# Loading and forming the layer-0 pair products in two column parts, with per-part semaphores, an earlier second pair load in the prologue and a shorter PE warm-up

A Trainium2 kernel in raw Bass, reviewed for correctness before it was run.

## The reference

~~~python
import numpy as np
import jax
import jax.numpy as jnp
def _softmax(x, axis=-1):
    return jax.nn.softmax(x, axis=axis)
def _gelu(x):
    return jax.nn.gelu(x, approximate=True)
def _silu(x):
    return jax.nn.silu(x)
def _sigmoid(x):
    return jax.nn.sigmoid(x)
def _layernorm(x, axis=-1, eps=1e-05):
    m = jnp.mean(x, axis=axis, keepdims=True)
    v = jnp.var(x, axis=axis, keepdims=True)
    return (x - m) / jnp.sqrt(v + eps)
def _scatter_add(tgt, idx, src, axis=0):
    return tgt.at[idx].add(src)
def _segment_sum(src, seg, n):
    return jax.ops.segment_sum(src, seg, n)
kernel_name = 'mk_dlrm_tower_d1_rec_r8_7601f8'
def setup_inputs(seed: int=0):
    np.random.seed(seed)
    _w = jnp.asarray
    def _rec_inputs():
        import jax
        import jax.numpy as jnp
        _tk = jax.random.key(seed)
        dense_ctx = jax.random.normal(jax.random.fold_in(_tk, 190), (1024, 16), jnp.float32)
        ids = jnp.stack([jax.random.randint(jax.random.fold_in(_tk, 200 + f), (1024,), 0, v, jnp.int32) for f, v in enumerate([12500, 12500, 125000, 125000, 125000, 1000, 1250, 12500, 1000, 125000, 1250, 12500, 1250, 12500, 125000, 12500, 125000, 1000, 125000, 1250, 125000, 1000, 12500, 125000, 12500, 1000, 12500, 1000, 1250, 12500, 12500, 1000, 1250, 1250, 125000, 1250, 125000, 1250, 125000])], axis=1)
        tbl_0 = 0.05 * jax.random.normal(jax.random.fold_in(_tk, 500 + 0), (12500, 16), jnp.float32)
        tbl_1 = 0.05 * jax.random.normal(jax.random.fold_in(_tk, 500 + 1), (12500, 16), jnp.float32)
        tbl_2 = 0.05 * jax.random.normal(jax.random.fold_in(_tk, 500 + 2), (125000, 16), jnp.float32)
        tbl_3 = 0.05 * jax.random.normal(jax.random.fold_in(_tk, 500 + 3), (125000, 16), jnp.float32)
        tbl_4 = 0.05 * jax.random.normal(jax.random.fold_in(_tk, 500 + 4), (125000, 16), jnp.float32)
        tbl_5 = 0.05 * jax.random.normal(jax.random.fold_in(_tk, 500 + 5), (1000, 16), jnp.float32)
        tbl_6 = 0.05 * jax.random.normal(jax.random.fold_in(_tk, 500 + 6), (1250, 16), jnp.float32)
        tbl_7 = 0.05 * jax.random.normal(jax.random.fold_in(_tk, 500 + 7), (12500, 16), jnp.float32)
        tbl_8 = 0.05 * jax.random.normal(jax.random.fold_in(_tk, 500 + 8), (1000, 16), jnp.float32)
        tbl_9 = 0.05 * jax.random.normal(jax.random.fold_in(_tk, 500 + 9), (125000, 16), jnp.float32)
        tbl_10 = 0.05 * jax.random.normal(jax.random.fold_in(_tk, 500 + 10), (1250, 16), jnp.float32)
        tbl_11 = 0.05 * jax.random.normal(jax.random.fold_in(_tk, 500 + 11), (12500, 16), jnp.float32)
        tbl_12 = 0.05 * jax.random.normal(jax.random.fold_in(_tk, 500 + 12), (1250, 16), jnp.float32)
        tbl_13 = 0.05 * jax.random.normal(jax.random.fold_in(_tk, 500 + 13), (12500, 16), jnp.float32)
        tbl_14 = 0.05 * jax.random.normal(jax.random.fold_in(_tk, 500 + 14), (125000, 16), jnp.float32)
        tbl_15 = 0.05 * jax.random.normal(jax.random.fold_in(_tk, 500 + 15), (12500, 16), jnp.float32)
        tbl_16 = 0.05 * jax.random.normal(jax.random.fold_in(_tk, 500 + 16), (125000, 16), jnp.float32)
        tbl_17 = 0.05 * jax.random.normal(jax.random.fold_in(_tk, 500 + 17), (1000, 16), jnp.float32)
        tbl_18 = 0.05 * jax.random.normal(jax.random.fold_in(_tk, 500 + 18), (125000, 16), jnp.float32)
        tbl_19 = 0.05 * jax.random.normal(jax.random.fold_in(_tk, 500 + 19), (1250, 16), jnp.float32)
        tbl_20 = 0.05 * jax.random.normal(jax.random.fold_in(_tk, 500 + 20), (125000, 16), jnp.float32)
        tbl_21 = 0.05 * jax.random.normal(jax.random.fold_in(_tk, 500 + 21), (1000, 16), jnp.float32)
        tbl_22 = 0.05 * jax.random.normal(jax.random.fold_in(_tk, 500 + 22), (12500, 16), jnp.float32)
        tbl_23 = 0.05 * jax.random.normal(jax.random.fold_in(_tk, 500 + 23), (125000, 16), jnp.float32)
        tbl_24 = 0.05 * jax.random.normal(jax.random.fold_in(_tk, 500 + 24), (12500, 16), jnp.float32)
        tbl_25 = 0.05 * jax.random.normal(jax.random.fold_in(_tk, 500 + 25), (1000, 16), jnp.float32)
        tbl_26 = 0.05 * jax.random.normal(jax.random.fold_in(_tk, 500 + 26), (12500, 16), jnp.float32)
        tbl_27 = 0.05 * jax.random.normal(jax.random.fold_in(_tk, 500 + 27), (1000, 16), jnp.float32)
        tbl_28 = 0.05 * jax.random.normal(jax.random.fold_in(_tk, 500 + 28), (1250, 16), jnp.float32)
        tbl_29 = 0.05 * jax.random.normal(jax.random.fold_in(_tk, 500 + 29), (12500, 16), jnp.float32)
        tbl_30 = 0.05 * jax.random.normal(jax.random.fold_in(_tk, 500 + 30), (12500, 16), jnp.float32)
        tbl_31 = 0.05 * jax.random.normal(jax.random.fold_in(_tk, 500 + 31), (1000, 16), jnp.float32)
        tbl_32 = 0.05 * jax.random.normal(jax.random.fold_in(_tk, 500 + 32), (1250, 16), jnp.float32)
        tbl_33 = 0.05 * jax.random.normal(jax.random.fold_in(_tk, 500 + 33), (1250, 16), jnp.float32)
        tbl_34 = 0.05 * jax.random.normal(jax.random.fold_in(_tk, 500 + 34), (125000, 16), jnp.float32)
        tbl_35 = 0.05 * jax.random.normal(jax.random.fold_in(_tk, 500 + 35), (1250, 16), jnp.float32)
        tbl_36 = 0.05 * jax.random.normal(jax.random.fold_in(_tk, 500 + 36), (125000, 16), jnp.float32)
        tbl_37 = 0.05 * jax.random.normal(jax.random.fold_in(_tk, 500 + 37), (1250, 16), jnp.float32)
        tbl_38 = 0.05 * jax.random.normal(jax.random.fold_in(_tk, 500 + 38), (125000, 16), jnp.float32)
        _rk = jax.random.fold_in(_tk, 7)
        W_top1 = 0.0693375 * jax.random.normal(jax.random.fold_in(_tk, 801), (208, 512), jnp.float32)
        W_top2 = 0.0441942 * jax.random.normal(jax.random.fold_in(_tk, 802), (512, 256), jnp.float32)
        W_top3 = 0.0625 * jax.random.normal(jax.random.fold_in(_tk, 803), (256, 1), jnp.float32)
        b_top1 = jnp.zeros((512,), jnp.float32)
        b_top2 = jnp.zeros((256,), jnp.float32)
        return (dense_ctx, ids, tbl_0, tbl_1, tbl_2, tbl_3, tbl_4, tbl_5, tbl_6, tbl_7, tbl_8, tbl_9, tbl_10, tbl_11, tbl_12, tbl_13, tbl_14, tbl_15, tbl_16, tbl_17, tbl_18, tbl_19, tbl_20, tbl_21, tbl_22, tbl_23, tbl_24, tbl_25, tbl_26, tbl_27, tbl_28, tbl_29, tbl_30, tbl_31, tbl_32, tbl_33, tbl_34, tbl_35, tbl_36, tbl_37, tbl_38, W_top1, b_top1, W_top2, b_top2, W_top3)
    dense_ctx, ids, tbl_0, tbl_1, tbl_2, tbl_3, tbl_4, tbl_5, tbl_6, tbl_7, tbl_8, tbl_9, tbl_10, tbl_11, tbl_12, tbl_13, tbl_14, tbl_15, tbl_16, tbl_17, tbl_18, tbl_19, tbl_20, tbl_21, tbl_22, tbl_23, tbl_24, tbl_25, tbl_26, tbl_27, tbl_28, tbl_29, tbl_30, tbl_31, tbl_32, tbl_33, tbl_34, tbl_35, tbl_36, tbl_37, tbl_38, W_top1, b_top1, W_top2, b_top2, W_top3 = _rec_inputs()
    def _L0_rec_setup():
        import jax, jax.numpy as jnp
        import numpy as np
        key = jax.random.key(seed)
        k1, k2, k3 = jax.random.split(key, 3)
        B, F0, D = (1024, 39, 16)
        L = 128
        hash_x = jax.random.normal(k1, (B, F0, D), dtype=jnp.float32)
        W0 = jax.random.normal(k2, (F0 * F0, L), dtype=jnp.float32) * 0.05
        W1 = jax.random.normal(k3, (F0 * (L // 2), L), dtype=jnp.float32) * 0.05
        return {'hash_x': hash_x, 'W0': W0, 'W1': W1}
    _L0_rec_all = _L0_rec_setup()
    _L0_rec_in = {k: v for k, v in _L0_rec_all.items() if k in ('W0', 'W1')}
    del _L0_rec_all
    return {'dense_ctx': dense_ctx, 'ids': ids, 'tbl_0': tbl_0, 'tbl_1': tbl_1, 'tbl_2': tbl_2, 'tbl_3': tbl_3, 'tbl_4': tbl_4, 'tbl_5': tbl_5, 'tbl_6': tbl_6, 'tbl_7': tbl_7, 'tbl_8': tbl_8, 'tbl_9': tbl_9, 'tbl_10': tbl_10, 'tbl_11': tbl_11, 'tbl_12': tbl_12, 'tbl_13': tbl_13, 'tbl_14': tbl_14, 'tbl_15': tbl_15, 'tbl_16': tbl_16, 'tbl_17': tbl_17, 'tbl_18': tbl_18, 'tbl_19': tbl_19, 'tbl_20': tbl_20, 'tbl_21': tbl_21, 'tbl_22': tbl_22, 'tbl_23': tbl_23, 'tbl_24': tbl_24, 'tbl_25': tbl_25, 'tbl_26': tbl_26, 'tbl_27': tbl_27, 'tbl_28': tbl_28, 'tbl_29': tbl_29, 'tbl_30': tbl_30, 'tbl_31': tbl_31, 'tbl_32': tbl_32, 'tbl_33': tbl_33, 'tbl_34': tbl_34, 'tbl_35': tbl_35, 'tbl_36': tbl_36, 'tbl_37': tbl_37, 'tbl_38': tbl_38, 'W_top1': W_top1, 'b_top1': b_top1, 'W_top2': W_top2, 'b_top2': b_top2, 'W_top3': W_top3, 'L0_rec_W0': _L0_rec_in['W0'], 'L0_rec_W1': _L0_rec_in['W1']}
def reference(dense_ctx, ids, tbl_0, tbl_1, tbl_2, tbl_3, tbl_4, tbl_5, tbl_6, tbl_7, tbl_8, tbl_9, tbl_10, tbl_11, tbl_12, tbl_13, tbl_14, tbl_15, tbl_16, tbl_17, tbl_18, tbl_19, tbl_20, tbl_21, tbl_22, tbl_23, tbl_24, tbl_25, tbl_26, tbl_27, tbl_28, tbl_29, tbl_30, tbl_31, tbl_32, tbl_33, tbl_34, tbl_35, tbl_36, tbl_37, tbl_38, W_top1, b_top1, W_top2, b_top2, W_top3, L0_rec_W0, L0_rec_W1):
    import jax
    import jax.numpy as jnp
    def _L0_rec_ref(hash_x, W0, W1):
        import jax, jax.numpy as jnp
        import numpy as np
        x0 = hash_x
        B, F0, D = x0.shape
        L = W0.shape[1]
        z0 = jnp.einsum('bid,bjd->bdij', x0, x0).reshape(B, D, F0 * F0)
        cur0 = jax.nn.relu(jnp.einsum('bdk,kl->bld', z0, W0))
        next_h, direct0 = jnp.split(cur0, 2, axis=1)
        Fk = next_h.shape[1]
        z1 = jnp.einsum('bid,bjd->bdij', x0, next_h).reshape(B, D, F0 * Fk)
        cur1 = jax.nn.relu(jnp.einsum('bdk,kl->bld', z1, W1))
        result = jnp.concatenate([direct0, cur1], axis=1)
        return jnp.sum(result, axis=-1)
    e = jnp.stack([tbl_0[ids[:, 0]], tbl_1[ids[:, 1]], tbl_2[ids[:, 2]], tbl_3[ids[:, 3]], tbl_4[ids[:, 4]], tbl_5[ids[:, 5]], tbl_6[ids[:, 6]], tbl_7[ids[:, 7]], tbl_8[ids[:, 8]], tbl_9[ids[:, 9]], tbl_10[ids[:, 10]], tbl_11[ids[:, 11]], tbl_12[ids[:, 12]], tbl_13[ids[:, 13]], tbl_14[ids[:, 14]], tbl_15[ids[:, 15]], tbl_16[ids[:, 16]], tbl_17[ids[:, 17]], tbl_18[ids[:, 18]], tbl_19[ids[:, 19]], tbl_20[ids[:, 20]], tbl_21[ids[:, 21]], tbl_22[ids[:, 22]], tbl_23[ids[:, 23]], tbl_24[ids[:, 24]], tbl_25[ids[:, 25]], tbl_26[ids[:, 26]], tbl_27[ids[:, 27]], tbl_28[ids[:, 28]], tbl_29[ids[:, 29]], tbl_30[ids[:, 30]], tbl_31[ids[:, 31]], tbl_32[ids[:, 32]], tbl_33[ids[:, 33]], tbl_34[ids[:, 34]], tbl_35[ids[:, 35]], tbl_36[ids[:, 36]], tbl_37[ids[:, 37]], tbl_38[ids[:, 38]]], axis=1)
    z = _L0_rec_ref(e, L0_rec_W0, L0_rec_W1)
    z = z.reshape(z.shape[0], -1)
    h = jnp.concatenate([z, dense_ctx], axis=1)
    h = jnp.maximum(h @ W_top1 + b_top1, 0.0)
    h = jnp.maximum(h @ W_top2 + b_top2, 0.0)
    y = h @ W_top3
    return y
_drawn_inputs = setup_inputs
def setup_inputs(seed=0):
    import zlib
    import numpy as np
    out = dict(_drawn_inputs(seed))
    spreads = {'b_top1': (0.0, 0.8), 'b_top2': (0.0, 0.443)}
    factors = {'tbl_0': 8.0,
     'tbl_1': 8.0,
     'tbl_2': 8.0,
     'tbl_3': 8.0,
     'tbl_4': 8.0,
     'tbl_5': 8.0,
     'tbl_6': 8.0,
     'tbl_7': 8.0,
     'tbl_8': 8.0,
     'tbl_9': 8.0,
     'tbl_10': 8.0,
     'tbl_11': 8.0,
     'tbl_12': 8.0,
     'tbl_13': 8.0,
     'tbl_14': 8.0,
     'tbl_15': 8.0,
     'tbl_16': 8.0,
     'tbl_17': 8.0,
     'tbl_18': 8.0,
     'tbl_19': 8.0,
     'tbl_20': 8.0,
     'tbl_21': 8.0,
     'tbl_22': 8.0,
     'tbl_23': 8.0,
     'tbl_24': 8.0,
     'tbl_25': 8.0,
     'tbl_26': 8.0,
     'tbl_27': 8.0,
     'tbl_28': 8.0,
     'tbl_29': 8.0,
     'tbl_30': 8.0,
     'tbl_31': 8.0,
     'tbl_32': 8.0,
     'tbl_33': 8.0,
     'tbl_34': 8.0,
     'tbl_35': 8.0,
     'tbl_36': 8.0,
     'tbl_37': 8.0,
     'tbl_38': 8.0,
     'L0_rec_W1': 8.0}
    for name, (base, spread) in spreads.items():
        noise = np.random.default_rng([zlib.crc32(name.encode()), seed]).standard_normal(out[name].shape)
        drawn = base * np.exp(spread * noise) if base else spread * noise
        out[name] = jnp.asarray(drawn.astype(out[name].dtype))
    for name, factor in factors.items():
        out[name] = (out[name] * factor).astype(out[name].dtype)
    return out
~~~

## The kernel before

This version passed the check below.

~~~python
from contextlib import ExitStack
import numpy as np
import concourse.bass as bass
from concourse import mybir
FIELDS, DIM, BATCH = 39, 16, 1024
HALF, WIDE = 64, 128
DENSE, TOP1, TOP2 = 16, 512, 256
P = 128
U = 512
S = U // DIM
UNITS = BATCH // S
RU = 4
ROUNDS = UNITS // RU
CYC, SHIFTS = 3, 7
PAIR0 = FIELDS * CYC
ROWS = FIELDS + CYC * SHIFTS - 1
GI, SI = 8, 5
GJ, TJ = 16, 4
FB, FG = P // S, 10
PLAIN = 2
SPLIT = TJ - PLAIN
SPLIT_TILES = [SI - 1, SI]
DIRECT_DENSE = HALF + DENSE
CHUNKS = [(0, 352), (352, 352), (704, 320)]
def tower(nc, table, ids, id_base, w0_ij, w0_ji, w1, dense_t, w_top1, b_top1, w_top2, b_top2,
          w_top3, out):
    f32, f32r, i32 = mybir.dt.float32, mybir.dt.float32r, mybir.dt.int32
    ALU, ACT, AX = mybir.AluOpType, mybir.ActivationFunctionType, mybir.AxisListType
    x_dram = nc.dram_tensor("x_dram", (UNITS, ROWS, U), f32, kind="Internal").ap()
    h_dram = nc.dram_tensor("h_dram", (UNITS, HALF, U), f32, kind="Internal").ap()
    X_UNIT, H_UNIT = ROWS * U, HALF * U
    with ExitStack() as ctx:
        def sb(name, shape, dtype=f32):
            return ctx.enter_context(nc.sbuf_tensor(name, shape, dtype))
        def ps(name, shape):
            return ctx.enter_context(nc.psum_tensor(name, shape, f32))
        def sem(name):
            return ctx.enter_context(nc.semaphore(name))
        w0_sb = sb("w0_sb", [PAIR0, SHIFTS, WIDE])
        w1_sb = sb("w1_sb", [P, PLAIN, SI, WIDE])
        w1_rest = sb("w1_rest", [P, WIDE])
        w1_hi = sb("w1_hi", [P, SPLIT, SI, WIDE], f32r)
        w1_lo = sb("w1_lo", [P, SPLIT, SI, WIDE], f32r)
        wt1_sb = sb("wt1_sb", [P, 2, TOP1])
        wt2_sb = sb("wt2_sb", [P, TOP1 // P, TOP2])
        wt3_sb = sb("wt3_sb", [P, TOP2 // P])
        bt1_sb = sb("bt1_sb", [P, TOP1 // P])
        bt2_sb = sb("bt2_sb", [P, TOP2 // P])
        ids_sb = sb("ids_sb", [P, UNITS * FG], i32)
        base_sb = sb("base_sb", [P, FG], i32)
        rows_sb = ids_sb
        idx = sb("idx", [P, RU * FG], i32)
        emb = [sb(f"emb{q}", [P, FG, DIM]) for q in range(RU)]
        base = sb("base", [PAIR0, U])
        shifted = sb("shifted", [PAIR0, SHIFTS, U])
        feat_rep = [sb(f"feat_rep{k}", [P, SI, U]) for k in range(2)]
        hid_rep = [sb(f"hid_rep{k}", [P, TJ, U]) for k in range(2)]
        z0 = sb("z0", [PAIR0, SHIFTS, U])
        zp = [sb(f"zp{k}", [P, SI, U]) for k in range(PLAIN)]
        zs = [sb(f"zs{k}", [P, SI, U]) for k in range(SPLIT)]
        z_hi = [sb(f"z_hi{k}", [P, SI, U], f32r) for k in range(SPLIT)]
        z_lo = [sb(f"z_lo{k}", [P, SI, U], f32r) for k in range(SPLIT)]
        act0 = [sb(f"act0_{k}", [P, U]) for k in range(2)]
        act1 = sb("act1", [P, U])
        low = sb("low", [P, BATCH])
        top0 = low[0:DIRECT_DENSE, :]
        y_sb = low[96:97, :]
        top1 = sb("top1", [P, BATCH])
        h1 = [sb(f"h1_{k}", [P, TOP1 // P, CHUNKS[0][1]]) for k in range(2)]
        h2 = [sb(f"h2_{k}", [P, TOP2 // P, CHUNKS[0][1]]) for k in range(2)]
        w0_back = z0[:, :, 0:WIDE]
        w1_whole = zs[0][:].rearrange("p s u -> p (s u)")[:, 0:SPLIT * SI * WIDE].rearrange("p (t s l) -> p t s l", t=SPLIT, s=SI)
        cur0 = [ps(f"cur0_{k}", [P, U]) for k in range(2)]
        cur1 = [ps(f"cur1_{k}", [P, U]) for k in range(2)]
        mlp_ps = [ps(f"mlp_ps{k}", [P, U]) for k in range(4)]
        ids_in = sem("ids_in")
        rows_made = sem("rows_made")
        idx_set = sem("idx_set")
        w0_in = sem("w0_in")
        w1_in = sem("w1_in")
        mlp_in = sem("mlp_in")
        w0_folded = sem("w0_folded")
        w1_rounded = sem("w1_rounded")
        w1_split = sem("w1_split")
        gathered = [sem(f"gathered{q}") for q in range(RU)]
        x_stored = [sem(f"x_stored{q}") for q in range(RU)]
        pair_in = sem("pair_in")
        feat_in = [sem(f"feat_in{k}") for k in range(2)]
        hid_in = [sem(f"hid_in{k}") for k in range(2)]
        z0_made = sem("z0_made")
        zp_made = sem("zp_made")
        zs_made = sem("zs_made")
        hi_made = sem("hi_made")
        lo_made = sem("lo_made")
        cur0_done = sem("cur0_done")
        zp_used = sem("zp_used")
        split_used = sem("split_used")
        act0_done = sem("act0_done")
        act1_done = sem("act1_done")
        h_stored = [sem(f"h_stored{k}") for k in range(2)]
        sum0_done = sem("sum0_done")
        sum1_done = sem("sum1_done")
        mlp_mm = sem("mlp_mm")
        mlp_act = sem("mlp_act")
        y_stored = sem("y_stored")
        X_STORES = FB + 2
        block = ctx.enter_context(nc.Block())
        def rounds(engine, body):
            body(0, True, False)
            with engine.Fori(1, ROUNDS - 1) as r:
                body(r, False, False)
            body(ROUNDS - 1, False, True)
        def groups(chunks, layer):
            return [(c, layer, m) for c in chunks for m in range({1: TOP1 // P, 2: TOP2 // P, 3: 1}[layer])]
        turns = [groups([0, 1], 1), groups([0, 1], 2), groups([0, 1], 3),
                 groups([2], 1) + groups([2], 2) + groups([2], 3)]
        order = [g for turn in turns for g in turn]
        place = {g: n for n, g in enumerate(order)}
        @block.gpsimd
        def _(pool):
            def gather(q, indices):
                for g in range(FG):
                    nc.gpsimd.indirect_dma_start(
                        emb[q][:, g, :], None, table,
                        bass.IndirectOffsetOnAxis(indices[:, g:g + 1], 0)).then_inc(gathered[q], 16)
            pool.wait_ge(rows_made, 1)
            for q in range(RU):
                gather(q, rows_sb[:, q * FG:(q + 1) * FG])
            with pool.Fori(1, ROUNDS) as r:
                for q in range(RU):
                    pool.wait_ge(gathered[q], 16 * FG * r)
                    pool.wait_ge(x_stored[q], 16 * X_STORES * r)
                nc.gpsimd.tensor_copy(idx[:], rows_sb[:, bass.ts(r, RU * FG)]).then_inc(idx_set, 1)
                pool.wait_ge(rows_made, 1)
                pool.wait_ge(idx_set, r)
                for q in range(RU):
                    gather(q, idx[:, q * FG:(q + 1) * FG])
        @block.sync
        def _(sp):
            sp.dma_start(ids_sb[:], ids).then_inc(ids_in, 16)
            sp.dma_start(base_sb[:], id_base).then_inc(ids_in, 16)
            sp.dma_start(w0_sb[:], w0_ij).then_inc(w0_in, 16)
            sp.dma_start(w0_back, w0_ji).then_inc(w0_in, 16)
            sp.dma_start(w1_whole, w1[:, PLAIN:]).then_inc(w1_in, 16)
            sp.dma_start(w1_sb[:], w1[:, 0:PLAIN]).then_inc(w1_in, 16)
            sp.dma_start(w1_rest[:], w1[:, PLAIN, SPLIT_TILES[0]]).then_inc(w1_in, 16)
            def body(r, first, last, prologue=False):
                x_at = [(RU * r + k) * X_UNIT for k in range(RU + 3)]
                h_at = [(RU * r + k) * H_UNIT for k in range(RU + 1)]
                if not isinstance(r, int):
                    x_at = [sp.snap(x) for x in x_at]
                    h_at = [sp.snap(x) for x in h_at]
                def store_x(k):
                    q = k % RU
                    sp.wait_ge(gathered[q], 16 * FG * (r + k // RU) + 16 * FG)
                    for row, fb, g in [(FG * fb, fb, 0) for fb in range(FB)] + [(FIELDS + 1, 0, 1), (FIELDS + FG, 1, 0)]:
                        sp.dma_start(bass.AP(x_dram.tensor, x_at[k] + row * U, [[DIM, S], [U, FG - g], [1, DIM]]),
                                     emb[q][fb * S:(fb + 1) * S, g:, :]).then_inc(x_stored[q], 16)
                def load_pair(k):
                    if not (prologue and k == 0):
                        sp.wait_ge(z0_made, RU * r + k)
                    sp.wait_ge(x_stored[k % RU], 16 * X_STORES * (r + k // RU) + 16 * X_STORES)
                    sp.dma_start(shifted[:], bass.AP(x_dram.tensor, x_at[k], [
                        [U, FIELDS], [SHIFTS * U, CYC], [1, SHIFTS * U]])).then_inc(pair_in, 16)
                    sp.dma_start(base[:], bass.AP(x_dram.tensor, x_at[k], [
                        [U, FIELDS], [0, CYC], [1, U]])).then_inc(pair_in, 16)
                def load_feat(k, free=True):
                    if free:
                        sp.wait_ge(zs_made, SPLIT * (RU * r + k) - SPLIT)
                    sp.dma_start(feat_rep[k % 2][:], bass.AP(x_dram.tensor, x_at[k], [
                        [0, GJ], [SI * U, GI], [1, SI * U]])).then_inc(feat_in[k % 2], 16)
                def hidden_round(k):
                    sp.wait_ge(act0_done, RU * r + k + 1)
                    sp.dma_start(bass.AP(h_dram.tensor, h_at[k], [[U, HALF], [1, U]]),
                                 act0[k % 2][HALF:, :]).then_inc(h_stored[k % 2], 16)
                    sp.wait_ge(h_stored[k % 2], 16 * (RU // 2) * r + 16 * (k // 2) + 16)
                    sp.dma_start(hid_rep[k % 2][:], bass.AP(h_dram.tensor, h_at[k], [
                        [TJ * U, GJ], [0, GI], [1, TJ * U]])).then_inc(hid_in[k % 2], 16)
                if prologue:
                    store_x(0)
                    load_pair(0)
                    load_feat(0, free=False)
                    store_x(1)
                    load_pair(1)
                    hidden_round(0)
                    store_x(2)
                    return
                for q in range(RU):
                    if q + 1 < RU or not last:
                        load_feat(q + 1, free=not (first and q == 0))
                    if q + 2 < RU or not last:
                        load_pair(q + 2)
                    if q + 1 < RU or not last:
                        hidden_round(q + 1)
                    if q + 3 < RU or not last:
                        store_x(q + 3)
            body(0, True, False, prologue=True)
            sp.dma_start(wt1_sb[0:HALF, 0, :], w_top1[0:HALF, :]).then_inc(mlp_in, 16)
            sp.dma_start(wt1_sb[:, 1, :], w_top1[HALF:HALF + P, :]).then_inc(mlp_in, 16)
            sp.dma_start(wt1_sb[HALF:DIRECT_DENSE, 0, :], w_top1[HALF + P:, :]).then_inc(mlp_in, 16)
            sp.dma_start(wt2_sb[:], w_top2.rearrange("(k p) m -> p k m", p=P)).then_inc(mlp_in, 16)
            sp.dma_start(wt3_sb[:], w_top3).then_inc(mlp_in, 16)
            sp.dma_start(bt1_sb[:], b_top1).then_inc(mlp_in, 16)
            sp.dma_start(bt2_sb[:], b_top2).then_inc(mlp_in, 16)
            sp.dma_start(top0[HALF:DIRECT_DENSE, :], dense_t).then_inc(mlp_in, 16)
            rounds(sp, body)
            sp.wait_ge(mlp_act, len(order))
            sp.dma_start(out.rearrange("b o -> o b"), y_sb[:]).then_inc(y_stored, 16)
            sp.wait_ge(y_stored, 16)
            for q in range(RU):
                sp.wait_ge(x_stored[q], 16 * X_STORES * ROUNDS)
            for k in range(2):
                sp.wait_ge(h_stored[k], 16 * UNITS // 2)
        @block.scalar
        def _(act):
            act.wait_ge(w1_in, 48)
            nc.scalar.activation(w1_hi[:], w1_whole, ACT.Copy).then_inc(w1_rounded, 1)
            def relu0(r, k, begin=False):
                act.wait_ge(cur0_done, RU * r + k + 1)
                if not begin:
                    act.wait_ge(h_stored[k % 2], 16 * (RU // 2) * r + 16 * (k // 2))
                    act.wait_ge(sum0_done, RU * r + k - 1)
                nc.scalar.activation(act0[k % 2][:], cur0[k % 2][:], ACT.Relu).then_inc(act0_done, 1)
            def relu1(r, k, begin=False):
                act.wait_ge(split_used, SPLIT * (RU * r + k) + SPLIT)
                if not begin:
                    act.wait_ge(sum1_done, RU * r + k)
                nc.scalar.activation(act1[:], cur1[k % 2][:], ACT.Relu).then_inc(act1_done, 1)
            def mlp(turn):
                for g in turn:
                    c, layer, m = g
                    n, width = place[g], CHUNKS[c][1]
                    act.wait_ge(mlp_mm, n + 1)
                    src = mlp_ps[n % 4]
                    if layer == 1:
                        nc.scalar.activation(h1[c % 2][:, m, 0:width], src[:, 0:width], ACT.Relu, bias=bt1_sb[:, m:m + 1]).then_inc(mlp_act, 1)
                    elif layer == 2:
                        nc.scalar.activation(h2[c % 2][:, m, 0:width], src[:, 0:width], ACT.Relu, bias=bt2_sb[:, m:m + 1]).then_inc(mlp_act, 1)
                    else:
                        at = CHUNKS[c][0]
                        nc.scalar.activation(y_sb[:, at:at + width], src[0:1, 0:width], ACT.Copy).then_inc(mlp_act, 1)
            def body(r, first, last):
                for q in range(RU):
                    begin = first and q == 0
                    if not begin:
                        relu1(r, q - 1, begin=first and q == 1)
                    if q + 1 < RU or not last:
                        relu0(r, q + 1, begin=begin)
                    for k in range(SPLIT):
                        act.wait_ge(zs_made, SPLIT * (RU * r + q) + k + 1)
                        if not begin:
                            act.wait_ge(split_used, SPLIT * (RU * r + q) - SPLIT + k + 1)
                        n = SPLIT_TILES[k]
                        nc.scalar.activation(z_hi[k][:, 0:n], zs[k][:, 0:n], ACT.Copy).then_inc(hi_made, 1)
                    if last and q < 3:
                        if q == 0:
                            act.wait_ge(mlp_in, 16 * 8)
                        mlp(turns[q])
            relu0(0, 0, begin=True)
            rounds(act, body)
            relu1(ROUNDS - 1, RU - 1)
            mlp(turns[3])
        @block.vector
        def _(dve):
            dve.wait_ge(ids_in, 32)
            nc.vector.tensor_tensor(rows_sb[:].rearrange("p (u g) -> p u g", g=FG), ids_sb[:].rearrange("p (u g) -> p u g", g=FG),
                                    base_sb[:].unsqueeze(1).broadcast_to([P, UNITS, FG]), ALU.add).then_inc(rows_made, 1)
            dve.wait_ge(w0_in, 32)
            nc.vector.tensor_tensor(w0_sb[:], w0_sb[:], w0_back, ALU.add).then_inc(w0_folded, 1)
            dve.wait_ge(w1_rounded, 1)
            nc.vector.tensor_tensor(w1_lo[:], w1_whole, w1_hi[:].bitcast(f32), ALU.subtract).then_inc(w1_split, 1)
            def make_z0(r, k, begin=False):
                dve.wait_ge(pair_in, 32 * (RU * r + k) + 32)
                if begin:
                    dve.wait_ge(w0_folded, 1)
                else:
                    dve.wait_ge(cur0_done, RU * r + k)
                nc.vector.tensor_tensor(z0[:], shifted[:], base[:].unsqueeze(1).broadcast_to([PAIR0, SHIFTS, U]), ALU.mult).then_inc(z0_made, 1)
            def product(out_, q, t):
                hid = hid_rep[q % 2][:, t, :].unsqueeze(1).broadcast_to([P, SI, U])
                return nc.vector.tensor_tensor(out_, feat_rep[q % 2][:], hid, ALU.mult)
            def samples(r, k):
                return bass.ds((RU * r + k) * S, S)
            def sum0(r, k):
                dve.wait_ge(act0_done, RU * r + k + 1)
                nc.vector.tensor_reduce(top0[0:HALF, samples(r, k)], act0[k % 2][0:HALF, :].rearrange("p (s d) -> p s d", d=DIM), AX.X, ALU.add).then_inc(sum0_done, 1)
            def sum1(r, k):
                dve.wait_ge(act1_done, RU * r + k + 1)
                nc.vector.tensor_reduce(top1[:, samples(r, k)], act1[:].rearrange("p (s d) -> p s d", d=DIM), AX.X, ALU.add).then_inc(sum1_done, 1)
            make_z0(0, 0, begin=True)
            sum0(0, 0)
            def body(r, first, last):
                for q in range(RU):
                    begin = first and q == 0
                    unit = RU * r + q
                    if q + 1 < RU or not last:
                        make_z0(r, q + 1)
                    dve.wait_ge(feat_in[q % 2], 16 * (RU // 2) * r + 16 * (q // 2) + 16)
                    dve.wait_ge(hid_in[q % 2], 16 * (RU // 2) * r + 16 * (q // 2) + 16)
                    for t in range(PLAIN):
                        if not begin:
                            dve.wait_ge(zp_used, (PLAIN + 1) * (unit - 1) + t + 1)
                        product(zp[t][:], q, t).then_inc(zp_made, 1)
                    for k in range(SPLIT):
                        if not begin:
                            dve.wait_ge(lo_made, SPLIT * unit - SPLIT + k + 1)
                            if k == 0:
                                dve.wait_ge(zp_used, (PLAIN + 1) * unit)
                        elif k == 0:
                            dve.wait_ge(w1_split, 1)
                        product(zs[k][:], q, PLAIN + k).then_inc(zs_made, 1)
                    if not begin:
                        sum1(r, q - 1)
                    for k in range(SPLIT):
                        dve.wait_ge(hi_made, SPLIT * unit + k + 1)
                        if not begin:
                            dve.wait_ge(split_used, SPLIT * unit - SPLIT + k + 1)
                        n = SPLIT_TILES[k]
                        nc.vector.tensor_tensor(z_lo[k][:, 0:n], zs[k][:, 0:n], z_hi[k][:, 0:n].bitcast(f32), ALU.subtract).then_inc(lo_made, 1)
                    if q + 1 < RU or not last:
                        sum0(r, q + 1)
            rounds(dve, body)
            sum1(ROUNDS - 1, RU - 1)
        @block.tensor
        def _(pe):
            def layer0(r, k, begin=False):
                pe.wait_ge(z0_made, RU * r + k + 1)
                if not begin:
                    pe.wait_ge(act0_done, RU * r + k - 1)
                for t in range(SHIFTS):
                    last = nc.tensor.matmul(cur0[k % 2][:], w0_sb[:, t, :], z0[:, t, :],
                                            start=t == 0, stop=t == SHIFTS - 1)
                last.then_inc(cur0_done, 1)
            def layer1(r, q, begin):
                bank = cur1[q % 2]
                unit = RU * r + q
                for t in range(PLAIN):
                    pe.wait_ge(zp_made, PLAIN * unit + t + 1)
                    if t == 0 and not begin:
                        pe.wait_ge(act1_done, unit - 1)
                    for s in range(SI):
                        last = nc.tensor.matmul(bank[:], w1_sb[:, t, s, :], zp[t][:, s, :],
                                                start=t == 0 and s == 0, stop=False)
                    last.then_inc(zp_used, 1)
                pe.wait_ge(zs_made, SPLIT * unit + 1)
                nc.tensor.matmul(bank[:], w1_rest[:], zs[0][:, SPLIT_TILES[0], :], start=False, stop=False).then_inc(zp_used, 1)
                for k in range(SPLIT):
                    pe.wait_ge(hi_made, SPLIT * unit + k + 1)
                    for s in range(SPLIT_TILES[k]):
                        nc.tensor.matmul(bank[:], w1_hi[:, k, s, :], z_hi[k][:, s, :], start=False, stop=False)
                        nc.tensor.matmul(bank[:], w1_lo[:, k, s, :], z_hi[k][:, s, :], start=False, stop=False)
                    pe.wait_ge(lo_made, SPLIT * unit + k + 1)
                    for s in range(SPLIT_TILES[k]):
                        end = k == SPLIT - 1 and s == SPLIT_TILES[k] - 1
                        last = nc.tensor.matmul(bank[:], w1_hi[:, k, s, :], z_lo[k][:, s, :], start=False, stop=end)
                    last.then_inc(split_used, 1)
            def mlp(turn):
                for g in turn:
                    c, layer, m = g
                    n, (at, width) = place[g], CHUNKS[c]
                    if n >= 4:
                        pe.wait_ge(mlp_act, n - 3)
                    bank = mlp_ps[n % 4]
                    if layer == 1:
                        for part, src in enumerate((top0, top1)):
                            last = nc.tensor.matmul(bank[:, 0:width], wt1_sb[0:src.shape[0], part, m * P:(m + 1) * P],
                                                    src[:, at:at + width], start=part == 0, stop=part == 1)
                    elif layer == 2:
                        pe.wait_ge(mlp_act, place[(c, 1, TOP1 // P - 1)] + 1)
                        for k in range(TOP1 // P):
                            last = nc.tensor.matmul(bank[:, 0:width], wt2_sb[:, k, m * P:(m + 1) * P],
                                                    h1[c % 2][:, k, 0:width], start=k == 0, stop=k == TOP1 // P - 1)
                    else:
                        pe.wait_ge(mlp_act, place[(c, 2, TOP2 // P - 1)] + 1)
                        for k in range(TOP2 // P):
                            last = nc.tensor.matmul(bank[0:1, 0:width], wt3_sb[:, k:k + 1],
                                                    h2[c % 2][:, k, 0:width], start=k == 0, stop=k == TOP2 // P - 1)
                    last.then_inc(mlp_mm, 1)
            def body(r, first, last):
                for q in range(RU):
                    if q + 1 < RU or not last:
                        layer0(r, q + 1, begin=first and q == 0)
                    if last and q < 3:
                        if q == 0:
                            pe.wait_ge(mlp_in, 16 * 8)
                            pe.wait_ge(sum0_done, CHUNKS[2][0] // S)
                            pe.wait_ge(sum1_done, CHUNKS[2][0] // S)
                        mlp(turns[q])
                    layer1(r, q, first and q < 2)
            pe.wait_ge(w0_folded, 1)
            pe.wait_ge(x_stored[0], 16 * X_STORES)
            for _ in range(10):
                nc.tensor.matmul(mlp_ps[3][:], w0_sb[:, 0, :], w0_sb[:, 0:U // WIDE, :], start=True, stop=True)
            layer0(0, 0, begin=True)
            pe.wait_ge(w1_split, 1)
            rounds(pe, body)
            pe.wait_ge(sum0_done, UNITS)
            pe.wait_ge(sum1_done, UNITS)
            mlp(turns[3])
def pair_rows():
    ij = np.full((FIELDS, CYC, SHIFTS), -1)
    ji = ij.copy()
    for i in range(FIELDS):
        for c in range(CYC):
            for t in range(SHIFTS):
                far = SHIFTS * c + t
                j = (i + far) % FIELDS
                if far <= FIELDS // 2:
                    ij[i, c, t] = i * FIELDS + j
                    if far:
                        ji[i, c, t] = j * FIELDS + i
    return ij.reshape(PAIR0, SHIFTS), ji.reshape(PAIR0, SHIFTS)
def kernel(**inputs):
    import concourse.bacc as bacc
    from concourse.bass_utils import run_bass_kernel_spmd
    a = {k: np.asarray(v) for k, v in inputs.items()}
    tables = [a[f"tbl_{f}"] for f in range(FIELDS)]
    begin = np.cumsum([0] + [t.shape[0] for t in tables])[:FIELDS].astype(np.int32)
    fields = np.append(np.arange(FIELDS), 0)
    ids = a["ids"][:, fields].reshape(UNITS, S, FB, FG).transpose(2, 1, 0, 3).reshape(P, UNITS * FG)
    id_base = np.repeat(begin[fields].reshape(FB, FG), S, axis=0)
    w0 = a["L0_rec_W0"]
    w0 = np.concatenate([np.concatenate([w0[:, HALF:], w0[:, :HALF]], 1), np.zeros((1, WIDE), w0.dtype)])
    ij, ji = pair_rows()
    w1 = a["L0_rec_W1"].reshape(FIELDS, HALF, WIDE)
    w1 = np.concatenate([w1, np.zeros((GI * SI - FIELDS, HALF, WIDE), w1.dtype)])
    w1 = w1.reshape(GI, SI, GJ, TJ, WIDE).transpose(2, 0, 3, 1, 4).reshape(P, TJ, SI, WIDE)
    arrays = {
        "table": np.concatenate(tables), "ids": ids, "id_base": id_base,
        "w0_ij": w0[ij], "w0_ji": w0[ji], "w1": w1, "dense_t": a["dense_ctx"].T,
        "w_top1": a["W_top1"], "w_top2": a["W_top2"],
        "b_top1": a["b_top1"].reshape(-1, P).T, "b_top2": a["b_top2"].reshape(-1, P).T,
        "w_top3": a["W_top3"].reshape(-1, P).T,
    }
    arrays = {k: np.ascontiguousarray(v) for k, v in arrays.items()}
    nc = bacc.Bacc("TRN2", target_bir_lowering=False, num_devices=1)
    aps = {k: nc.dram_tensor(k, v.shape, mybir.dt.from_np(v.dtype), kind="ExternalInput").ap() for k, v in arrays.items()}
    out = nc.dram_tensor("out", (BATCH, 1), mybir.dt.float32, kind="ExternalOutput").ap()
    tower(nc, out=out, **aps)
    r = run_bass_kernel_spmd(nc, [arrays], core_ids=[0])
    return r.results[0]["out"]
~~~

## The change

The shifted copy of a unit's embeddings is loaded in two column groups, shifts 0 to 2 and shifts 3 to 6, each with its own DMA semaphore, and the base copy is loaded first with a semaphore of its own. VectorE multiplies each group as soon as it lands, and TensorE begins the layer-0 matmuls after the first product instead of waiting for the whole tile. In the prologue the feature load for unit 0 moves behind the second pair load, so that the load needed sooner is issued sooner. The warm-up run of matmuls drops from ten to eight.

~~~diff
--- before.py
+++ after.py
@@ -12,8 +12,9 @@
 RU = 4
 ROUNDS = UNITS // RU
 CYC, SHIFTS = 3, 7
 PAIR0 = FIELDS * CYC
+PARTS0 = [(0, 3), (3, SHIFTS)]
 ROWS = FIELDS + CYC * SHIFTS - 1
 GI, SI = 8, 5
 GJ, TJ = 16, 4
 FB, FG = P // S, 10
@@ -83,9 +84,10 @@
         w1_rounded = sem("w1_rounded")
         w1_split = sem("w1_split")
         gathered = [sem(f"gathered{q}") for q in range(RU)]
         x_stored = [sem(f"x_stored{q}") for q in range(RU)]
-        pair_in = sem("pair_in")
+        base_in = sem("base_in")
+        shifted_in = [sem(f"shifted_in{n}") for n in range(len(PARTS0))]
         feat_in = [sem(f"feat_in{k}") for k in range(2)]
         hid_in = [sem(f"hid_in{k}") for k in range(2)]
         z0_made = sem("z0_made")
         zp_made = sem("zp_made")
@@ -157,14 +159,15 @@
                         sp.dma_start(bass.AP(x_dram.tensor, x_at[k] + row * U, [[DIM, S], [U, FG - g], [1, DIM]]),
                                      emb[q][fb * S:(fb + 1) * S, g:, :]).then_inc(x_stored[q], 16)
                 def load_pair(k):
                     if not (prologue and k == 0):
-                        sp.wait_ge(z0_made, RU * r + k)
+                        sp.wait_ge(z0_made, len(PARTS0) * (RU * r + k))
                     sp.wait_ge(x_stored[k % RU], 16 * X_STORES * (r + k // RU) + 16 * X_STORES)
-                    sp.dma_start(shifted[:], bass.AP(x_dram.tensor, x_at[k], [
-                        [U, FIELDS], [SHIFTS * U, CYC], [1, SHIFTS * U]])).then_inc(pair_in, 16)
                     sp.dma_start(base[:], bass.AP(x_dram.tensor, x_at[k], [
-                        [U, FIELDS], [0, CYC], [1, U]])).then_inc(pair_in, 16)
+                        [U, FIELDS], [0, CYC], [1, U]])).then_inc(base_in, 16)
+                    for n, (t0, t1) in enumerate(PARTS0):
+                        sp.dma_start(shifted[:, t0:t1, :], bass.AP(x_dram.tensor, x_at[k] + t0 * U, [
+                            [U, FIELDS], [SHIFTS * U, CYC], [1, (t1 - t0) * U]])).then_inc(shifted_in[n], 16)
                 def load_feat(k, free=True):
                     if free:
                         sp.wait_ge(zs_made, SPLIT * (RU * r + k) - SPLIT)
                     sp.dma_start(feat_rep[k % 2][:], bass.AP(x_dram.tensor, x_at[k], [
@@ -178,11 +181,11 @@
                         [TJ * U, GJ], [0, GI], [1, TJ * U]])).then_inc(hid_in[k % 2], 16)
                 if prologue:
                     store_x(0)
                     load_pair(0)
-                    load_feat(0, free=False)
                     store_x(1)
                     load_pair(1)
+                    load_feat(0, free=False)
                     hidden_round(0)
                     store_x(2)
                     return
                 for q in range(RU):
@@ -269,14 +272,17 @@
             nc.vector.tensor_tensor(w0_sb[:], w0_sb[:], w0_back, ALU.add).then_inc(w0_folded, 1)
             dve.wait_ge(w1_rounded, 1)
             nc.vector.tensor_tensor(w1_lo[:], w1_whole, w1_hi[:].bitcast(f32), ALU.subtract).then_inc(w1_split, 1)
             def make_z0(r, k, begin=False):
-                dve.wait_ge(pair_in, 32 * (RU * r + k) + 32)
+                dve.wait_ge(base_in, 16 * (RU * r + k) + 16)
                 if begin:
                     dve.wait_ge(w0_folded, 1)
                 else:
                     dve.wait_ge(cur0_done, RU * r + k)
-                nc.vector.tensor_tensor(z0[:], shifted[:], base[:].unsqueeze(1).broadcast_to([PAIR0, SHIFTS, U]), ALU.mult).then_inc(z0_made, 1)
+                for n, (t0, t1) in enumerate(PARTS0):
+                    dve.wait_ge(shifted_in[n], 16 * (RU * r + k) + 16)
+                    nc.vector.tensor_tensor(z0[:, t0:t1, :], shifted[:, t0:t1, :],
+                                            base[:].unsqueeze(1).broadcast_to([PAIR0, t1 - t0, U]), ALU.mult).then_inc(z0_made, 1)
             def product(out_, q, t):
                 hid = hid_rep[q % 2][:, t, :].unsqueeze(1).broadcast_to([P, SI, U])
                 return nc.vector.tensor_tensor(out_, feat_rep[q % 2][:], hid, ALU.mult)
             def samples(r, k):
@@ -323,14 +329,15 @@
             sum1(ROUNDS - 1, RU - 1)
         @block.tensor
         def _(pe):
             def layer0(r, k, begin=False):
-                pe.wait_ge(z0_made, RU * r + k + 1)
                 if not begin:
                     pe.wait_ge(act0_done, RU * r + k - 1)
-                for t in range(SHIFTS):
-                    last = nc.tensor.matmul(cur0[k % 2][:], w0_sb[:, t, :], z0[:, t, :],
-                                            start=t == 0, stop=t == SHIFTS - 1)
+                for n, (t0, t1) in enumerate(PARTS0):
+                    pe.wait_ge(z0_made, len(PARTS0) * (RU * r + k) + n + 1)
+                    for t in range(t0, t1):
+                        last = nc.tensor.matmul(cur0[k % 2][:], w0_sb[:, t, :], z0[:, t, :],
+                                                start=t == 0, stop=t == SHIFTS - 1)
                 last.then_inc(cur0_done, 1)
             def layer1(r, q, begin):
                 bank = cur1[q % 2]
                 unit = RU * r + q
@@ -388,9 +395,9 @@
                         mlp(turns[q])
                     layer1(r, q, first and q < 2)
             pe.wait_ge(w0_folded, 1)
             pe.wait_ge(x_stored[0], 16 * X_STORES)
-            for _ in range(10):
+            for _ in range(8):
                 nc.tensor.matmul(mlp_ps[3][:], w0_sb[:, 0, :], w0_sb[:, 0:U // WIDE, :], start=True, stop=True)
             layer0(0, 0, begin=True)
             pe.wait_ge(w1_split, 1)
             rounds(pe, body)
~~~

## The check

The check is the build for the chip, then a run in the instruction-level simulator with its race detector on. The run must end, and the outputs must be finite and agree with the reference within bounds. The ways it can end:

A. it passes
B. a data race: two accesses to the same memory (SBUF, PSUM or DRAM) that nothing orders, a PSUM bank conflict among them
C. a semaphore race: a wait that different increments can meet, or an increment or clear that is not ordered with a wait and can change what the wait sees
D. deadlock or hang: instructions wait on each other for ever, whether the build finds the cycle, the simulator stops, or the run times out
E. NaN or inf turns up in an output or on the way
F. wrong values: finite, but they differ from the reference by more than the check allows
G. a read of memory that was never written or still holds another tile's data, or an access out of bounds
H. the build refuses the kernel: no space, an operand or instruction that the hardware rules do not allow, or a check of the builder such as low-precision accumulation
I. the chip stops the program with an error

## The review, before the run

Numbers used: `UNITS` is 32, `RU` 4, `ROUNDS` 8, `len(PARTS0)` 2. Let u = RU*r + k.

**z0_made.** Only `make_z0` increments it, twice per unit and in VectorE program order, so it ends at 64. TensorE waits for 2u+1 before t = 0..2 and for 2u+2 before t = 3..6; its last wait is 64. `load_pair` waits for 2u, meaning both products of units 0..u-1. These are its only two waiters, and both were rescaled. Partial counts from one in-order engine are already used by `zs_made` and `zp_made`.

**base and shifted.** SP writes them and VectorE reads them. The overwrite for unit u follows `sp.wait_ge(z0_made, len(PARTS0) * (RU * r + k))`, so both reads of `base` are over. Only unit 0 skips the wait, and nothing has read the tiles by then. The two parts write disjoint columns.

**base_in and shifted_in.** Each takes 16 per unit, and VectorE waits for 16u+16. The next DMA on the same semaphore is issued only after z0_made reaches 2(u+1), which VectorE reaches after passing those waits. Hence one DMA is in flight per semaphore, and no other increment can fill a count. No use of `pair_in` is left.

**z0.** VectorE writes unit u after `cur0_done` >= u, which follows all seven matmuls of unit u-1. While TensorE reads t < 3, VectorE writes only columns 3..6. The alias `w0_back` lies in `z0`; `w0_folded` is waited on before the first product, and so before both parts.

**PSUM.** The wait `act0_done` >= u-1 now comes before the z0 waits and still frees bank u%2. `start` is at t = 0 and `stop` at t = 6 across the two parts. No other matmul comes between them in TensorE's program.

**Prologue order.** `load_pair(1)` needs z0_made >= 2. That needs the unit-0 loads, the folded W0, and (by VectorE order) the W1 split; SP issued all of those DMAs earlier. VectorE then waits in `sum0(0, 0)` for the unit-0 matmuls and Relu, and neither needs features. `feat_in[0]` is waited on only after `make_z0(0, 1)`, so the later `load_feat(0, free=False)` closes no cycle. Its DRAM rows are covered by the x_stored[0] wait in `load_pair(0)`. `hidden_round(0)` needs only the first Relu.

**Loop ends.** `load_pair` covers units 0 and 1 in the prologue and then q+2, stopping at unit 31. `make_z0` and `layer0` cover 0 and then q+1, also to 31.

**Indices.** Partition (i, c) of a part reads rows i+7c+t0 up to i+7c+t1-1. The highest is 38+14+6 = 58, and `ROWS` is 59. `store_x` writes rows 0..39, 40..48 and 49..58, so every row read was written.

**DMA shapes.** This place deserves the least trust. The destination is now a column slice, 117 partitions by 1536 or 2048 contiguous elements; the source is 39 x 3 x the same run. Element counts agree and the runs are equal. The old full-tile load already paired 117 partitions with 39 x 3. What is new is that the rows are no longer adjacent in the flat tile, so a builder that had collapsed the whole tile could object. The `emb[q][..., g:, :]` stores with g = 1 already use a partial-row SBUF slice. The offset `x_at[k] + t0 * U` has the form `store_x` uses.

**Operands.** Both VectorE inputs start at partition 0. The broadcast of `base` has the old form with a smaller count.

**Numerics and resources.** Matmul order and values are unchanged. Two semaphores are added, for about 41 against the 256 on the core in the Trainium skill's overview page, of which some are reserved. No SBUF is added. The warm-up bank `mlp_ps[3]` is rewritten with `start` before real use.

A 94%, B 1%, C 1%, D 1%, E 0.3%, F 0.7%, G 0.5%, H 1.3%, I 0.2%.

Forecast: A

## The result

The version passed the check.

## Which parts matter

Each of these was run through the same check:

- the change without its part at lines 327 to 392 (from `pe.wait_ge(z0_made, RU * r + k + 1)`) of the kernel before: failed with a data race ("RaceCondition: Single-core race (core 0) / WRITE(z0) without proper synchronization with prior op READ(z0) which is PE instruction #14, but this WRITE is only synchronized with PE instructions through #0. / Prior Instruction I-1505 :  PE Matmult out=[dt.float32@cur0_0_set:[[512, 128], [1, 512]]] in=[dt.float32@z0_set+1536:[[3584, 117], [1, 512]], dt.float32@w0_sb_set+384:[[896, 117], [1, 128]]] start_tensor_calc=False stop_tensor_calc=False tile_size=(128, 128) tile_position=(0, 0) ")

## Why

The version passed. The change turns one increment of `z0_made` per unit into two, so every wait on it must be rescaled. Let u = RU*r + k.

**z0, VectorE to TensorE: settled by a run.** `make_z0` writes columns 0 to 2, increments, writes columns 3 to 6, and increments again. TensorE waits with `pe.wait_ge(z0_made, len(PARTS0) * (RU * r + k) + n + 1)`: 2u+1 before the first group and 2u+2 before the second.

The run without the TensorE part (old `layer0` and ten warm-up matmuls) fails with a data race. There the wait is u+1, so for unit 0 it is met by the first product alone, and all seven matmuls may go. The message names `z0_set+1536` and `w0_sb_set+384`. 1536 is 3 × 512 and 384 is 3 × 128, so the matmul is t = 3, the first column of the second group. The bank is `cur0_0`. Ten warm-ups plus four matmuls make fourteen, which fits "PE instruction #14" of unit 0 if only matmuls are counted, from one.

VectorE's write of columns 3 to 6 was unordered with that read. In later units the old wait lags further: for unit 1 it asks for 2, which unit 0 already supplies. No run reports those later trips.

**z0, TensorE back to VectorE.** `dve.wait_ge(cur0_done, RU * r + k)` stands before both products, and `cur0_done` comes from the seventh matmul. While TensorE reads the first group, VectorE writes only the second. Signalling after the first group would let VectorE overwrite columns still being read (not run).

**base and shifted.** SP reloads them only after `sp.wait_ge(z0_made, len(PARTS0) * (RU * r + k))`, when both products of unit u-1 are done. Left at `RU * r + k`, unit 1 would need a count of 1, and `base` could be replaced while the second product reads it (not run).

**DMA counts.** `base_in` and each `shifted_in[n]` take 16 per unit. The next DMA on each is issued after VectorE has passed the current wait, so one DMA per semaphore is in flight. If both parts shared one semaphore and VectorE waited for half the total, increments of the second DMA could help fill the first count. The Trainium skill's page on DMA describes this hazard. That variant was not run.

**Prologue.** In SP's order `load_pair(1)` now precedes `load_feat(0, free=False)`. SP's wait there needs `z0_made` at 2, held by VectorE in `make_z0(0, 0, begin=True)`. That needs the unit-0 loads, the W0 fold and the W1 split. SP issued their DMAs earlier, and none needs `feat_rep`. VectorE's first `feat_in[0]` wait comes after `make_z0(0, 1)`. So no cycle closes.

**Numbers.** `start` stays at t = 0, `stop` at t = 6, and matmul order is unchanged.

**Not settled.** The TensorE part also held the change from ten warm-ups to eight; neither was taken out alone. The load split, the rescaled SP wait and the moved feature load have no run of their own. Nothing printed shows whether the split saves time.

## On a chip

The new loads were checked by the build and in the simulator, not on a chip. The Trainium skill's DMA page says an SP-issued DMA on fewer than 16 engines raises its semaphore early by the remainder, so only the full 16 counts. On `base_in` and `shifted_in` the code waits for full multiples of 16 with one DMA in flight per semaphore, so that rule is kept there. Nothing shown covers a chip run, how the chip carries out the column-sliced destination, or the effect of eight warm-up matmuls on speed.

## The review in hindsight

The forecast was right. The deciding step was the count under **z0_made**: "TensorE waits for 2u+1 before t = 0..2 and for 2u+2 before t = 3..6", with the remark that both waiters were rescaled. The run without the TensorE part confirms that the split can break here: with the old wait, the t = 3 matmul of the second group races with VectorE's write.

The place the review trusted least was the column-sliced DMA destination, which the build accepted. That caution was reasonable, because no earlier code loaded `shifted` by column slice. The review gave the right values but did not say what the old wait would have allowed. Putting u = 0 into `RU * r + k + 1` gives 1, which the first product alone satisfies, so the race could have been predicted by reading.

## What to carry to other kernels

When a producer's single increment is split into several, list every wait on that semaphore and recompute each one, both the consumer's and the one that guards reuse of the producer's inputs. Put the first unit into the old wait: if one partial increment meets it, the consumer may touch the part not yet written, and the race detector reported exactly that here. Give each DMA part in flight its own semaphore unless the wait is for the sum of all parts in flight, and check that the next DMA on a semaphore cannot be issued before a wait for the current one, the consumer's or the issuer's own, has been passed.
